# A change to a kernel

A Trainium2 kernel in raw Bass. Each change is traced through the code before it is run; then its result is given, and at the end why.

## The inputs

From the reference program:

~~~python
kernel_name = 'mk_dlrm_tower_d1_rec_r8_6bf48a'
~~~

The reference program's inputs, by name, type and shape:

~~~text
dense_ctx: float32 [512, 16]
ids: int32 [512, 39]
tbl_0: float32 [12500, 16]
tbl_1: float32 [1000, 16]
tbl_2: float32 [125000, 16]
tbl_3: float32 [1000, 16]
tbl_4: float32 [125000, 16]
tbl_5: float32 [12500, 16]
tbl_6: float32 [1000, 16]
tbl_7: float32 [125000, 16]
tbl_8: float32 [12500, 16]
tbl_9: float32 [1000, 16]
tbl_10: float32 [12500, 16]
tbl_11: float32 [125000, 16]
tbl_12: float32 [125000, 16]
tbl_13: float32 [125000, 16]
tbl_14: float32 [1250, 16]
tbl_15: float32 [1000, 16]
tbl_16: float32 [125000, 16]
tbl_17: float32 [1000, 16]
tbl_18: float32 [1250, 16]
tbl_19: float32 [12500, 16]
tbl_20: float32 [125000, 16]
tbl_21: float32 [12500, 16]
tbl_22: float32 [125000, 16]
tbl_23: float32 [125000, 16]
tbl_24: float32 [1000, 16]
tbl_25: float32 [1000, 16]
tbl_26: float32 [125000, 16]
tbl_27: float32 [1000, 16]
tbl_28: float32 [1250, 16]
tbl_29: float32 [125000, 16]
tbl_30: float32 [12500, 16]
tbl_31: float32 [125000, 16]
tbl_32: float32 [12500, 16]
tbl_33: float32 [12500, 16]
tbl_34: float32 [12500, 16]
tbl_35: float32 [125000, 16]
tbl_36: float32 [12500, 16]
tbl_37: float32 [12500, 16]
tbl_38: float32 [1000, 16]
W_top1: float32 [400, 512]
b_top1: float32 [512]
W_top2: float32 [512, 256]
b_top2: float32 [256]
W_top3: float32 [256, 1]
L0_rec_W0: float32 [128, 1521]
L0_rec_b0: float32 [128]
L0_rec_W1: float32 [128, 4992]
L0_rec_b1: float32 [128]
L0_rec_W2: float32 [128, 4992]
L0_rec_b2: float32 [128]
~~~

## The kernel

This version passes the check below.

~~~python
import concourse.bass as bass
from concourse import mybir
from contextlib import ExitStack
FP32 = mybir.dt.float32
FP32R = mybir.dt.float32r
INT32 = mybir.dt.int32
ALU = mybir.AluOpType
ACT = mybir.ActivationFunctionType
AX = mybir.AxisListType
B, F, D, H, CTX = 512, 39, 16, 128, 16
TOP1, TOP2 = 512, 256
BLOCK_B, MACRO_B, TILE_B = 128, 32, 8
BLOCKS = B // BLOCK_B
MACROS = BLOCK_B // MACRO_B
TILES = MACRO_B // TILE_B
COLS = MACRO_B * D
SHIFTS = (F + 1) // 2
STACK = 3
ROWS = STACK * F
GROUPS = -(-SHIFTS // STACK)
SHIFT = [[k + GROUPS * i for i in range(STACK)] for k in range(GROUPS)]
GROUP_ROWS = [F * sum(s < SHIFTS for s in SHIFT[k]) for k in range(GROUPS)]
XX_ROWS = ROWS + GROUPS - 1
Z_RING = 3
QUADS = 10
GATHERS = -(-MACRO_B // STACK)
GATHER_ROWS = [F * sum(c * GATHERS + g < MACRO_B for c in range(STACK)) for g in range(GATHERS)]
STAGE_COLS = [D * min(GATHERS, MACRO_B - c * GATHERS) for c in range(STACK)]
G_BATCH = [range(8, GATHERS), range(0, 3), range(3, 6), range(6, 8)]
G_AHEAD = [2, 3, 3, 3]
EMBS = 4
S_COLUMNS = 2
S_PAIR = [1 + 9 * k // 2 for k in range(GROUPS)]
S_ADD = [s + 6 for s in S_PAIR]
S_Z1 = 1
Q_X2 = 7
Q_LAYER2 = 4
S_Z3, S_Z3_STEP, S_Z3_OUT, S_H1, S_H2, S_Y = 15, 5, 23, 26, 31, 35
QUAD_J = [list(range(36, 39))] + [list(range(4 * q, 4 * q + 4)) for q in range(9)]
SLOTS = TILES * QUADS
RING = 5
GJ = F + 1
C1 = TOP1 // 128
C2 = TOP2 // 128
W1_PARTS = 3
TILES_BLOCK = MACROS * TILES
CHAIN_TILE = 20
A_TILE = 5
SUM_TILE = 3
def need(engine, sem, value):
    if isinstance(value, int) and value <= 0:
        return
    engine.wait_ge(sem, value)
def build(nc, table, ids, base_d, eye_d, w0_d, w1_d, w2_d, b1_d, cols_d, wt1_d, wt2_d, ctx_d, out):
    with ExitStack() as ctx:
        def sb(name, shape, dt=FP32):
            return ctx.enter_context(nc.sbuf_tensor(name, shape, dt))
        def bank(name):
            return ctx.enter_context(nc.psum_tensor(name, [128, 512], FP32))
        def sem(name):
            return ctx.enter_context(nc.semaphore(name))
        row_of = sb("row_of", [ROWS, MACROS * BLOCKS * GATHERS], INT32)
        base = sb("base", [ROWS, MACROS * BLOCKS * GATHERS], INT32)
        idx_all = sb("idx_all", [ROWS, MACROS * BLOCKS * GATHERS], INT32)
        emb = sb("emb", [ROWS, EMBS, GATHERS * D])
        xx = sb("xx", [XX_ROWS, 2, COLS])
        eye = sb("eye", [2 * F, 2 * F])
        w0 = sb("w0", [ROWS, GROUPS * H])
        w1h = sb("w1h", [H, F * H], FP32R)
        w1l = sb("w1l", [H, F * H], FP32R)
        w2 = sb("w2", [H, F, H])
        g_all = sb("g_all", [H, GJ, BLOCK_B])
        w1_raw = g_all[:, 0:F, :].rearrange("k j h -> k (j h)")
        b1 = sb("b1", [128, H])
        cols = sb("cols", [128, C1 + 2 * C2 + 2])
        b2d = sb("b2d", [128, 1])
        wt1 = sb("wt1", [128, 3, TOP1])
        wt1c = sb("wt1c", [CTX, TOP1])
        wt2 = sb("wt2", [128, C1, TOP2])
        ctxt = sb("ctxt", [CTX, B])
        fac_a = sb("fac_a", [ROWS, 2, COLS])
        fac_b = sb("fac_b", [ROWS, GROUPS, COLS])
        w0_parts = fac_b[:].rearrange("p k c -> p (k c)")[:, 0:2 * GROUPS * H].rearrange("p (a h) -> p a h", a=2)
        z0 = sb("z0", [ROWS, Z_RING, COLS])
        x1f = sb("x1f", [H, COLS])
        x1h = sb("x1h", [H, 2, COLS], FP32R)
        x1l = sb("x1l", [H, 2, COLS], FP32R)
        x0t = sb("x0t", [128, 2, TILES, GJ])
        bd = sb("bd", [128, 2, TILES, TILE_B, GJ])
        start = sb("start", [128, 2, 3, H])
        prod = sb("prod", [128, 2, 4, 4 * H])
        parts = sb("parts", [128, 2, 8, H])
        chain = parts[:, :, 0:4, :]
        prod_sum = parts[:, :, 4:8, :].rearrange("p t a h -> p t (a h)")
        x2t = sb("x2t", [128, 2, H])
        z1 = sb("z1", [H, B])
        z2 = sb("z2", [H, BLOCK_B])
        z3 = sb("z3", [H, BLOCK_B])
        h1 = sb("h1", [128, C1, BLOCK_B])
        h2 = sb("h2", [128, C2, BLOCK_B])
        y = sb("y", [1, B])
        bt1 = [cols[:, c:c + 1] for c in range(C1)]
        bt2 = [cols[:, C1 + c:C1 + c + 1] for c in range(C2)]
        wt3 = [cols[:, C1 + C2 + c:C1 + C2 + c + 1] for c in range(C2)]
        b0 = cols[:, C1 + 2 * C2:C1 + 2 * C2 + 1]
        b2 = cols[:, C1 + 2 * C2 + 1:C1 + 2 * C2 + 2]
        p_u = [bank(f"p_u{i}") for i in range(RING)]
        p_x1 = bank("p_x1")
        p_g = bank("p_g")
        p_tower = bank("p_tower")
        idx_in = sem("idx_in")
        eye_in = sem("eye_in")
        w0_in = sem("w0_in")
        w1_in = [sem(f"w1_in{i}") for i in range(W1_PARTS)]
        w2_in = sem("w2_in")
        b1_in = sem("b1_in")
        cols_in = sem("cols_in")
        tower_in = sem("tower_in")
        idx_made = sem("idx_made")
        gathered = [sem(f"gathered{i}") for i in range(EMBS)]
        ones_set = sem("ones_set")
        w0_summed = sem("w0_summed")
        w1h_made = sem("w1h_made")
        w1l_made = sem("w1l_made")
        b2d_made = sem("b2d_made")
        x0_in = sem("x0_in")
        xx_in = sem("xx_in")
        xt_full = sem("xt_full")
        x0t_made = sem("x0t_made")
        a_in = [sem("a_in0"), sem("a_in1")]
        b_in = [sem(f"b_in{k}") for k in range(GROUPS)]
        z0_made = sem("z0_made")
        l0_added = sem("l0_added")
        x1f_made = sem("x1f_made")
        x1h_made = sem("x1h_made")
        x1l_made = sem("x1l_made")
        z1_made = sem("z1_made")
        bd_cleared = sem("bd_cleared")
        bd_in = [sem("bd_in0"), sem("bd_in1")]
        u_full = sem("u_full")
        a_scaled = sem("a_scaled")
        chained = sem("chained")
        summed = sem("summed")
        x2_made = sem("x2_made")
        g_full = sem("g_full")
        g_kept = sem("g_kept")
        z3_full = sem("z3_full")
        z3_made = sem("z3_made")
        h1_full = sem("h1_full")
        h1_made = sem("h1_made")
        h2_full = sem("h2_full")
        h2_made = sem("h2_made")
        y_full = sem("y_full")
        y_made = sem("y_made")
        stored = sem("stored")
        block = ctx.enter_context(nc.Block())
        def over_blocks(body):
            for n in range(BLOCKS):
                body(n, n > 0, n < BLOCKS - 1)
        @block.sync
        def _(sp):
            def spread(M, par, first=False):
                e = M % EMBS
                sp.wait_ge(gathered[e], 16 * GATHERS * (M // EMBS + 1))
                at = 0
                for c in range(STACK):
                    sp.dma_start(xx[0:F, par, at:at + STAGE_COLS[c]],
                                 emb[c * F:(c + 1) * F, e, 0:STAGE_COLS[c]]).then_inc(x0_in, 16)
                    at += STAGE_COLS[c]
                sp.wait_ge(x0_in, 16 * STACK * (M + 1))
                for row in range(F, XX_ROWS, F):
                    rows = min(F, XX_ROWS - row)
                    sp.dma_start(xx[row:row + rows, par, :], xx[0:rows, par, :]).then_inc(xx_in, 16)
                sp.wait_ge(xx_in, 16 * STACK * (M + 1))
                for i in range(STACK):
                    row = -GROUPS * i % F
                    sp.dma_start(fac_a[i * F:(i + 1) * F, par, :], xx[row:row + F, par, :]).then_inc(a_in[par], 16)
                if first:
                    sp.wait_ge(w0_summed, 1)
                for k in range(GROUPS):
                    need(sp, z0_made, GROUPS * (M - 1) + k + 1)
                    sp.dma_start(fac_b[0:GROUP_ROWS[k], k, :], xx[k:k + GROUP_ROWS[k], par, :]).then_inc(b_in[k], 16)
            def place_bd(par):
                for b in range(TILE_B):
                    sp.dma_start(bd[b * D:(b + 1) * D, par, :, b, :], x0t[b * D:(b + 1) * D, par, :, :]
                                 ).then_inc(bd_in[par], 16)
            def body(n, has_prev, has_next):
                for m in range(MACROS):
                    M = n * MACROS + m
                    if has_next or m < MACROS - 2:
                        spread(M + 2, m % 2)
                    elif m < MACROS - 1:
                        sp.wait_ge(z0_made, GROUPS * (M + 2))
                    if has_next or m < MACROS - 1:
                        need(sp, g_full, TILES * M)
                        place_bd((m + 1) % 2)
            sp.dma_start(row_of[:], ids).then_inc(idx_in, 16)
            sp.dma_start(base[:], base_d).then_inc(idx_in, 16)
            sp.dma_start(eye[:], eye_d).then_inc(eye_in, 16)
            sp.dma_start(fac_b[:].rearrange("p k c -> p (k c)")[:, 0:2 * GROUPS * H], w0_d).then_inc(w0_in, 16)
            step = F * H // W1_PARTS
            for i in range(W1_PARTS):
                sp.dma_start(w1_raw[:, i * step:(i + 1) * step], w1_d[:, i * step:(i + 1) * step]).then_inc(w1_in[i], 16)
            sp.dma_start(cols[:], cols_d).then_inc(cols_in, 16)
            sp.dma_start(b1[:], b1_d).then_inc(b1_in, 16)
            spread(0, 0, first=True)
            spread(1, 1)
            sp.wait_ge(x0t_made, 1)
            sp.wait_ge(bd_cleared, 1)
            place_bd(0)
            sp.dma_start(w2[:].rearrange("k j h -> k (j h)"), w2_d).then_inc(w2_in, 16)
            sp.dma_start(wt1[:], wt1_d[0:3 * 128, :].rearrange("(c p) n -> p c n", p=128)).then_inc(tower_in, 16)
            sp.dma_start(wt1c[:], wt1_d[3 * 128:3 * 128 + CTX, :]).then_inc(tower_in, 16)
            sp.dma_start(wt2[:], wt2_d.rearrange("(c p) n -> p c n", p=128)).then_inc(tower_in, 16)
            sp.dma_start(ctxt[:], ctx_d).then_inc(tower_in, 16)
            over_blocks(body)
            sp.wait_ge(y_made, BLOCKS)
            sp.dma_start(out.rearrange("b a -> a b"), y[:]).then_inc(stored, 16)
            sp.wait_ge(stored, 16)
        @block.gpsimd
        def _(pool):
            def gather(M, g):
                rows, e, at = GATHER_ROWS[g], M % EMBS, GATHERS * M + g
                nc.gpsimd.indirect_dma_start(
                    out=emb[0:rows, e, g * D:(g + 1) * D], out_offset=None, in_=table,
                    in_offset=bass.IndirectOffsetOnAxis(ap=idx_all[0:rows, at:at + 1], axis=0)).then_inc(gathered[e], 16)
            def body(n, has_prev, has_next):
                for tt in range(TILES_BLOCK):
                    T = n * TILES_BLOCK + tt
                    p, m, t = tt % 2, tt // TILES, tt % TILES
                    pool.wait_ge(a_scaled, A_TILE * T + 3)
                    need(pool, x2_made, T - 1)
                    nc.gpsimd.tensor_tensor(out=prod_sum[:, p, :], in0=prod[:, p, 0, :], in1=prod[:, p, 1, :],
                                            op=ALU.add).then_inc(summed, 1)
                    for i in (2, 3):
                        pool.wait_ge(a_scaled, A_TILE * T + 2 + i)
                        pool.wait_ge(summed, SUM_TILE * T + i - 1)
                        nc.gpsimd.tensor_tensor(out=prod_sum[:, p, :], in0=prod_sum[:, p, :], in1=prod[:, p, i, :],
                                                op=ALU.add).then_inc(summed, 1)
                    gathers = G_BATCH[t] if has_next or m < MACROS - G_AHEAD[t] else ()
                    M = n * MACROS + m + G_AHEAD[t]
                    if 0 in gathers:
                        need(pool, x0_in, 16 * STACK * (M - EMBS + 1))
                    for g in gathers:
                        gather(M, g)
            pool.wait_ge(idx_made, 1)
            for M in (0, 1):
                for g in range(GATHERS):
                    gather(M, g)
            for g in range(8):
                gather(2, g)
            over_blocks(body)
        @block.scalar
        def _(act):
            def evac_x0t(M, pair, par):
                act.wait_ge(xt_full, M + 1)
                need(act, chained, CHAIN_TILE * TILES * (M - 1))
                need(act, a_scaled, A_TILE * TILES * (M - 1))
                need(act, bd_in[par], 16 * TILE_B * pair)
                nc.scalar.activation(x0t[:, par, :, 0:F],
                                     p_x1[:, 0:TILES * 2 * F].rearrange("p (t j) -> p t j", j=2 * F)[:, :, 0:F],
                                     ACT.Copy).then_inc(x0t_made, 1)
            def evac_x1(M):
                act.wait_ge(l0_added, GROUPS * (M + 1))
                need(act, z1_made, M)
                need(act, x1l_made, M)
                need(act, x1h_made, M)
                nc.scalar.activation(x1f[:], p_x1[:], ACT.Identity, bias=b0).then_inc(x1f_made, 1)
            def make_x1h(M, par):
                act.wait_ge(x1f_made, M + 1)
                need(act, u_full, SLOTS * (M - 1))
                nc.scalar.activation(x1h[:, par, :], x1f[:], ACT.Copy).then_inc(x1h_made, 1)
            def keep_g(T, tt):
                act.wait_ge(g_full, T + 1)
                nc.scalar.activation(g_all[:, :, TILE_B * tt:TILE_B * (tt + 1)],
                                     p_g[:, 0:TILE_B * GJ].rearrange("h (b j) -> h j b", j=GJ),
                                     ACT.Copy).then_inc(g_kept, 1)
            def scale_quad(T, tt, q):
                p, par, t = tt % 2, (tt // TILES) % 2, tt % TILES
                act.wait_ge(u_full, QUADS * T + q + 1)
                if q == 0:
                    need(act, chained, CHAIN_TILE * (T - 2) + 4)
                    dst = start[:, p].rearrange("p a h -> p (a h)")
                else:
                    need(act, summed, SUM_TILE * (T - 2) + 3)
                    dst = prod[:, p, q // 2 - 1, :]
                u = p_u[(QUADS * tt + q) % RING]
                for i, j in enumerate(QUAD_J[q]):
                    last = nc.scalar.activation(dst[:, i * H:(i + 1) * H], u[:, i * H:(i + 1) * H], ACT.Copy,
                                                scale=x0t[:, par, t, j:j + 1])
                last.then_inc(a_scaled, 1)
            def tower_z(n):
                act.wait_ge(g_kept, TILES_BLOCK * (n + 1))
                nc.scalar.activation(z2[:], g_all[:, F, :], ACT.Copy).then_inc(z3_made, 1)
                act.wait_ge(z3_full, n + 1)
                nc.scalar.activation(z3[:], p_tower[:, 0:BLOCK_B], ACT.Identity, bias=b2d[:]).then_inc(z3_made, 1)
            def tower_h1(n, p_h1):
                act.wait_ge(h1_full, n + 1)
                for c in range(C1):
                    nc.scalar.activation(h1[:, c, :], p_h1[:, c * BLOCK_B:(c + 1) * BLOCK_B], ACT.Relu,
                                         bias=bt1[c]).then_inc(h1_made, 1)
            def tower_h2(n):
                act.wait_ge(h2_full, n + 1)
                for c in range(C2):
                    nc.scalar.activation(h2[:, c, :], p_tower[:, c * BLOCK_B:(c + 1) * BLOCK_B], ACT.Relu,
                                         bias=bt2[c]).then_inc(h2_made, 1)
            def tower_y(n):
                act.wait_ge(y_full, n + 1)
                nc.scalar.activation(y[0:1, bass.ds(BLOCK_B * n, BLOCK_B)], p_tower[0:1, 0:BLOCK_B],
                                     ACT.Copy).then_inc(y_made, 1)
            def body(n, has_prev, has_next):
                for m in range(MACROS):
                    M = n * MACROS + m
                    prepares = has_next or m < MACROS - 1
                    act.wait_ge(x0t_made, M + 1)
                    for s in range(SLOTS):
                        tt = m * TILES + s // QUADS
                        q = s % QUADS
                        T = n * TILES_BLOCK + tt
                        if prepares and s == S_COLUMNS:
                            evac_x0t(M + 1, n * (MACROS // 2) + (m + 1) // 2, (m + 1) % 2)
                        if prepares and s == S_ADD[-1]:
                            evac_x1(M + 1)
                            make_x1h(M + 1, (m + 1) % 2)
                        if q == Q_LAYER2 and (has_prev or tt > 1):
                            if tt == 2:
                                need(act, z3_made, 2 * n)
                            keep_g(T - 2, (tt - 2) % TILES_BLOCK)
                        if has_prev and m == 0:
                            if s == S_Z3_OUT:
                                tower_z(n - 1)
                            if s == S_H1:
                                tower_h1(n - 1, p_tower)
                            if s == S_H2:
                                tower_h2(n - 1)
                            if s == S_Y:
                                tower_y(n - 1)
                        if q % 2 == 0:
                            scale_quad(T, tt, q)
            step = F * H // W1_PARTS
            for i in range(W1_PARTS):
                act.wait_ge(w1_in[i], 16)
                nc.scalar.activation(w1h[:, i * step:(i + 1) * step], w1_raw[:, i * step:(i + 1) * step],
                                     ACT.Copy).then_inc(w1h_made, 1)
            act.wait_ge(cols_in, 16)
            nc.scalar.mul(b2d[:], b2, float(D)).then_inc(b2d_made, 1)
            act.wait_ge(b2d_made, 1)
            act.wait_ge(ones_set, 1)
            evac_x0t(0, 0, 0)
            evac_x1(0)
            make_x1h(0, 0)
            act.wait_ge(w1l_made, W1_PARTS)
            over_blocks(body)
            n = BLOCKS - 1
            for tt in (TILES_BLOCK - 2, TILES_BLOCK - 1):
                keep_g(TILES_BLOCK * n + tt, tt)
            tower_z(n)
            tower_h1(n, p_u[0])
            tower_h2(n)
            tower_y(n)
        @block.vector
        def _(dve):
            def product(M, pair, par, k):
                rows = GROUP_ROWS[k]
                dve.wait_ge(a_in[par], 16 * STACK * (pair + 1))
                dve.wait_ge(b_in[k], 16 * (M + 1))
                need(dve, l0_added, GROUPS * M + max(k - Z_RING + 1, 0))
                nc.vector.tensor_tensor(out=z0[0:rows, k % Z_RING, :], in0=fac_b[0:rows, k, :], in1=fac_a[0:rows, par, :],
                                        op=ALU.mult).then_inc(z0_made, 1)
            def make_x1l(M, par):
                dve.wait_ge(x1h_made, M + 1)
                need(dve, u_full, SLOTS * (M - 1))
                nc.vector.tensor_tensor(out=x1l[:, par, :], in0=x1f[:], in1=x1h[:, par, :].bitcast(FP32),
                                        op=ALU.subtract).then_inc(x1l_made, 1)
            def sum_z1(M):
                dve.wait_ge(x1f_made, M + 1)
                nc.vector.tensor_reduce(out=z1[:, bass.ds(M * MACRO_B, MACRO_B)],
                                        in_=x1f[:].rearrange("h (b d) -> h b d", d=D),
                                        op=ALU.add, axis=AX.X).then_inc(z1_made, 1)
            def chain_quad(T, tt, q):
                p, par, t = tt % 2, (tt // TILES) % 2, tt % TILES
                k = q // 2
                dve.wait_ge(u_full, QUADS * T + q + 1)
                if k == 0:
                    dve.wait_ge(a_scaled, A_TILE * T + 1)
                    need(dve, x2_made, T - 1)
                u = p_u[(QUADS * tt + q) % RING]
                for i, j in enumerate(QUAD_J[q]):
                    if k == 0:
                        add = b1[:] if i == 0 else start[:, p, i - 1, :]
                    else:
                        add = chain[:, p, i, :]
                        dve.wait_ge(chained, CHAIN_TILE * T + 4 * (k - 1) + i + 1)
                    nc.vector.scalar_tensor_tensor(
                        out=chain[:, p, i, :], in0=u[:, i * H:(i + 1) * H], scalar=x0t[:, par, t, j:j + 1],
                        in1=add, op0=ALU.mult, op1=ALU.add).then_inc(chained, 1)
            def fold_x2(T, p):
                dve.wait_ge(chained, CHAIN_TILE * (T + 1))
                dve.wait_ge(summed, SUM_TILE * (T + 1))
                need(dve, g_full, T - 1)
                nc.vector.tensor_reduce(out=x2t[:, p, :], in_=parts[:, p].rearrange("p a h -> p h a"),
                                        op=ALU.add, axis=AX.X).then_inc(x2_made, 1)
            def body(n, has_prev, has_next):
                for m in range(MACROS):
                    M = n * MACROS + m
                    prepares = has_next or m < MACROS - 1
                    dve.wait_ge(x0t_made, M + 1)
                    for s in range(SLOTS):
                        tt = m * TILES + s // QUADS
                        q = s % QUADS
                        T = n * TILES_BLOCK + tt
                        if q == Q_X2 and (has_prev or tt > 0):
                            fold_x2(T - 1, (tt + 1) % 2)
                        if s == S_Z1:
                            sum_z1(M)
                        for k in range(GROUPS):
                            if prepares and s == S_PAIR[k]:
                                product(M + 1, n * (MACROS // 2) + (m + 1) // 2, (m + 1) % 2, k)
                        if prepares and s == S_ADD[-1] + 1:
                            make_x1l(M + 1, (m + 1) % 2)
                        if q % 2 == 1:
                            chain_quad(T, tt, q)
            dve.wait_ge(idx_in, 32)
            nc.vector.tensor_tensor(out=idx_all[:], in0=row_of[:], in1=base[:], op=ALU.add).then_inc(idx_made, 1)
            nc.vector.memset(bd[:], 0.0).then_inc(bd_cleared, 1)
            nc.vector.memset(x0t[:], 1.0).then_inc(ones_set, 1)
            dve.wait_ge(w0_in, 16)
            nc.vector.tensor_tensor(out=w0[:], in0=w0_parts[:, 0], in1=w0_parts[:, 1], op=ALU.add).then_inc(w0_summed, 1)
            step = F * H // W1_PARTS
            for i in range(W1_PARTS):
                dve.wait_ge(w1h_made, i + 1)
                nc.vector.tensor_tensor(out=w1l[:, i * step:(i + 1) * step], in0=w1_raw[:, i * step:(i + 1) * step],
                                        in1=w1h[:, i * step:(i + 1) * step].bitcast(FP32),
                                        op=ALU.subtract).then_inc(w1l_made, 1)
            dve.wait_ge(b1_in, 16)
            for k in range(GROUPS):
                product(0, 0, 0, k)
            make_x1l(0, 0)
            over_blocks(body)
            T = TILES_BLOCK * BLOCKS - 1
            fold_x2(T, T % 2)
        @block.tensor
        def _(pe):
            def columns_on_partitions(M, par):
                pe.wait_ge(xx_in, 16 * STACK * (M + 1))
                need(pe, x1f_made, M)
                for t in range(TILES):
                    last = nc.tensor.transpose(p_x1[:, t * 2 * F:(t + 1) * 2 * F],
                                               xx[0:2 * F, par, t * 128:(t + 1) * 128], eye[:])
                last.then_inc(xt_full, 1)
            def add_group(M, k):
                rows = GROUP_ROWS[k]
                if k == 0:
                    pe.wait_ge(x0t_made, M + 1)
                pe.wait_ge(z0_made, GROUPS * M + k + 1)
                nc.tensor.matmul(p_x1[:], w0[0:rows, k * H:(k + 1) * H], z0[0:rows, k % Z_RING, :],
                                 start=(k == 0), stop=(k == GROUPS - 1)).then_inc(l0_added, 1)
            def bank_free(T, q):
                T0, q0 = divmod(QUADS * T + q - RING, QUADS)
                if T0 < 0:
                    return
                if q0 % 2 == 0:
                    pe.wait_ge(a_scaled, A_TILE * T0 + q0 // 2 + 1)
                else:
                    pe.wait_ge(chained, CHAIN_TILE * T0 + 4 * (q0 // 2 + 1))
            def quad(T, tt, q):
                par, t = (tt // TILES) % 2, tt % TILES
                bank_free(T, q)
                js = QUAD_J[q]
                u = p_u[(QUADS * tt + q) % RING][:, 0:len(js) * H]
                xh = x1h[:, par, t * 128:(t + 1) * 128]
                xl = x1l[:, par, t * 128:(t + 1) * 128]
                wh = w1h[:, js[0] * H:(js[-1] + 1) * H]
                wl = w1l[:, js[0] * H:(js[-1] + 1) * H]
                nc.tensor.matmul(u, xh, wh, start=True, stop=False)
                nc.tensor.matmul(u, xh, wl, start=False, stop=False)
                nc.tensor.matmul(u, xl, wh, start=False, stop=True).then_inc(u_full, 1)
            def layer2(T, tt, pair, par):
                t, p = tt % TILES, tt % 2
                pe.wait_ge(x2_made, T + 1)
                pe.wait_ge(bd_in[par], 16 * TILE_B * (pair + 1))
                need(pe, g_kept, T)
                nc.tensor.matmul(p_g[:, 0:TILE_B * GJ], x2t[:, p, :], bd[:, par, t].rearrange("p b j -> p (b j)"),
                                 start=True, stop=True).then_inc(g_full, 1)
            def tower_z3(n, j0, j1):
                if j0 == 0:
                    pe.wait_ge(g_kept, TILES_BLOCK * (n + 1))
                    pe.wait_ge(w2_in, 16)
                for j in range(j0, j1):
                    last = nc.tensor.matmul(p_tower[:, 0:BLOCK_B], w2[:, j, :], g_all[:, j, :],
                                            start=(j == 0), stop=(j == F - 1))
                if j1 == F:
                    last.then_inc(z3_full, 1)
            def tower_1_early(n, p_h1):
                pe.wait_ge(tower_in, 64)
                pe.wait_ge(z1_made, MACROS * (n + 1))
                for c in range(C1):
                    o, h = p_h1[:, c * BLOCK_B:(c + 1) * BLOCK_B], slice(c * 128, (c + 1) * 128)
                    nc.tensor.matmul(o, wt1[:, 0, h], z1[:, bass.ds(BLOCK_B * n, BLOCK_B)], start=(c == 0), stop=False)
                    nc.tensor.matmul(o, wt1c[:, h], ctxt[:, bass.ds(BLOCK_B * n, BLOCK_B)], start=False, stop=False)
            def tower_1_late(n, p_h1):
                pe.wait_ge(z3_made, 2 * (n + 1))
                for c in range(C1):
                    o, h = p_h1[:, c * BLOCK_B:(c + 1) * BLOCK_B], slice(c * 128, (c + 1) * 128)
                    nc.tensor.matmul(o, wt1[:, 1, h], z2[:], start=False, stop=False)
                    last = nc.tensor.matmul(o, wt1[:, 2, h], z3[:], start=False, stop=(c == C1 - 1))
                last.then_inc(h1_full, 1)
            def tower_2(n):
                for i in range(C1):
                    pe.wait_ge(h1_made, C1 * n + i + 1)
                    for c in range(C2):
                        last = nc.tensor.matmul(p_tower[:, c * BLOCK_B:(c + 1) * BLOCK_B], wt2[:, i, c * 128:(c + 1) * 128],
                                                h1[:, i, :], start=(i == 0 and c == 0),
                                                stop=(i == C1 - 1 and c == C2 - 1))
                last.then_inc(h2_full, 1)
            def tower_3(n):
                pe.wait_ge(h2_made, C2 * (n + 1))
                for i in range(C2):
                    last = nc.tensor.matmul(p_tower[0:1, 0:BLOCK_B], wt3[i], h2[:, i, :], start=(i == 0), stop=(i == C2 - 1))
                last.then_inc(y_full, 1)
            def prepare(M, par, s):
                if s == S_COLUMNS:
                    columns_on_partitions(M, par)
                for k in range(GROUPS):
                    if s == S_ADD[k]:
                        add_group(M, k)
            def body(n, has_prev, has_next):
                for m in range(MACROS):
                    M = n * MACROS + m
                    pe.wait_ge(x1h_made, M + 1)
                    pe.wait_ge(x1l_made, M + 1)
                    for s in range(SLOTS):
                        tt = m * TILES + s // QUADS
                        q = s % QUADS
                        T = n * TILES_BLOCK + tt
                        if has_next or m < MACROS - 1:
                            prepare(M + 1, (m + 1) % 2, s)
                        if q == Q_LAYER2 and (has_prev or tt > 1):
                            mm = (tt - 2) // TILES
                            layer2(T - 2, (tt - 2) % TILES_BLOCK, n * (MACROS // 2) + mm // 2, mm % 2)
                        if has_prev and m == 0:
                            if S_Z3 <= s < S_Z3_OUT:
                                tower_z3(n - 1, S_Z3_STEP * (s - S_Z3), min(F, S_Z3_STEP * (s - S_Z3 + 1)))
                            if s == S_H1:
                                pe.wait_ge(z3_made, 2 * n)
                                tower_1_early(n - 1, p_tower)
                                tower_1_late(n - 1, p_tower)
                            if s == S_H2:
                                pe.wait_ge(h1_made, C1 * n)
                                tower_2(n - 1)
                            if s == S_Y:
                                tower_3(n - 1)
                        quad(T, tt, q)
            pe.wait_ge(eye_in, 16)
            pe.wait_ge(w0_summed, 1)
            columns_on_partitions(0, 0)
            for k in range(GROUPS):
                add_group(0, k)
            pe.wait_ge(w1l_made, W1_PARTS)
            over_blocks(body)
            n = BLOCKS - 1
            T = TILES_BLOCK * BLOCKS - 1
            pair = MACROS * BLOCKS // 2 - 1
            layer2(T - 1, TILES_BLOCK - 2, pair, 1)
            bank_free(T + 1, 0)
            tower_1_early(n, p_u[0])
            layer2(T, TILES_BLOCK - 1, pair, 1)
            tower_z3(n, 0, F)
            tower_1_late(n, p_u[0])
            tower_2(n)
            tower_3(n)
def kernel(**inputs):
    import numpy as np
    import concourse.bacc as bacc
    from concourse.bass_utils import run_bass_kernel_spmd
    x = {k: np.asarray(v) for k, v in inputs.items()}
    f32 = np.float32
    w0 = x["L0_rec_W0"].reshape(H, F, F)
    w0ab = np.zeros((STACK, F, 2, GROUPS, H), f32)
    for k in range(GROUPS):
        for i in range(STACK):
            a, b = (np.arange(F) - GROUPS * i) % F, (np.arange(F) + k) % F
            if SHIFT[k][i] < SHIFTS:
                w0ab[i, :, 0, k] = w0[:, a, b].T
            if 0 < SHIFT[k][i] < SHIFTS:
                w0ab[i, :, 1, k] = w0[:, b, a].T
    w0ab = w0ab.reshape(ROWS, 2 * GROUPS * H)
    w_j = {n: x[f"L0_rec_W{n}"].reshape(H, F, H).transpose(2, 1, 0).reshape(H, F * H) for n in (1, 2)}
    cols = np.concatenate([x["b_top1"].reshape(C1, 128).T, x["b_top2"].reshape(C2, 128).T,
                           x["W_top3"].reshape(C2, 128).T, x["L0_rec_b0"][:, None], x["L0_rec_b2"][:, None]], axis=1)
    sizes = [x[f"tbl_{f}"].shape[0] for f in range(F)]
    samples = np.pad(x["ids"].reshape(-1, MACRO_B, F), ((0, 0), (0, STACK * GATHERS - MACRO_B), (0, 0)))
    ids = samples.reshape(-1, STACK, GATHERS, F).transpose(1, 3, 0, 2).reshape(ROWS, -1)
    first_row = np.concatenate([[0], np.cumsum(sizes)[:-1]]).astype(np.int32)
    base = np.broadcast_to(np.tile(first_row, STACK)[:, None], ids.shape)
    arrays = {
        "table": np.concatenate([x[f"tbl_{f}"] for f in range(F)]),
        "ids": ids, "base": base,
        "eye": np.eye(2 * F, dtype=f32),
        "w0ab": w0ab, "w1": w_j[1], "w2": w_j[2],
        "b1": np.broadcast_to(x["L0_rec_b1"], (128, H)),
        "cols": cols, "wt1": x["W_top1"], "wt2": x["W_top2"], "ctx": x["dense_ctx"].T,
    }
    arrays = {k + "_in": np.ascontiguousarray(v) for k, v in arrays.items()}
    nc = bacc.Bacc("TRN2", target_bir_lowering=False, num_devices=1)
    def declare(name, a):
        return nc.dram_tensor(name, a.shape, mybir.dt.from_np(a.dtype), kind="ExternalInput").ap()
    args = [declare(name, a) for name, a in arrays.items()]
    out = nc.dram_tensor("out", (B, 1), FP32, kind="ExternalOutput").ap()
    build(nc, *args, out)
    result = run_bass_kernel_spmd(nc, [arrays], core_ids=[0])
    return result.results[0]["out"]
~~~

## The check

Each version is built for the chip and then run in the instruction-level simulator with its race detector on. The run must end, and the outputs must be finite and agree with the reference within bounds. A version can fail by a data race, a semaphore race, a deadlock, NaN or inf, wrong values, a read of memory that it has not written, or a refusal by the build. The simulator fills memory that was never written with NaN and refuses most reads of bytes that still belong to an earlier tile.

## Change 1, to the kernel above

~~~diff
--- before.py
+++ after.py
@@ -35,7 +35,8 @@
 S_Z1 = 1
 Q_X2 = 7
 Q_LAYER2 = 4
-S_Z3, S_Z3_STEP, S_Z3_OUT, S_H1, S_H2, S_Y = 15, 5, 23, 26, 31, 35
+S_Z3, S_Z3_STEP, S_Z3_OUT, S_H1, S_H2, S_Y = 15, 5, 23, 26, 31, 36
+HALF_B = TILE_B // 2
 QUAD_J = [list(range(36, 39))] + [list(range(4 * q, 4 * q + 4)) for q in range(9)]
 SLOTS = TILES * QUADS
 RING = 5
@@ -108,6 +109,7 @@
         p_x1 = bank("p_x1")
         p_g = bank("p_g")
         p_tower = bank("p_tower")
+        g_banks = (p_g, p_tower)
         idx_in = sem("idx_in")
         eye_in = sem("eye_in")
         w0_in = sem("w0_in")
@@ -272,9 +274,11 @@
                 nc.scalar.activation(x1h[:, par, :], x1f[:], ACT.Copy).then_inc(x1h_made, 1)
             def keep_g(T, tt):
                 act.wait_ge(g_full, T + 1)
-                nc.scalar.activation(g_all[:, :, TILE_B * tt:TILE_B * (tt + 1)],
-                                     p_g[:, 0:TILE_B * GJ].rearrange("h (b j) -> h j b", j=GJ),
-                                     ACT.Copy).then_inc(g_kept, 1)
+                for i in range(2):
+                    b = TILE_B * tt + HALF_B * i
+                    nc.scalar.activation(g_all[:, :, b:b + HALF_B],
+                                         g_banks[i][:, 0:HALF_B * GJ].rearrange("h (b j) -> h j b", j=GJ),
+                                         ACT.Copy).then_inc(g_kept, 1)
             def scale_quad(T, tt, q):
                 p, par, t = tt % 2, (tt // TILES) % 2, tt % TILES
                 act.wait_ge(u_full, QUADS * T + q + 1)
@@ -290,7 +294,7 @@
                                                 scale=x0t[:, par, t, j:j + 1])
                 last.then_inc(a_scaled, 1)
             def tower_z(n):
-                act.wait_ge(g_kept, TILES_BLOCK * (n + 1))
+                act.wait_ge(g_kept, 2 * TILES_BLOCK * (n + 1))
                 nc.scalar.activation(z2[:], g_all[:, F, :], ACT.Copy).then_inc(z3_made, 1)
                 act.wait_ge(z3_full, n + 1)
                 nc.scalar.activation(z3[:], p_tower[:, 0:BLOCK_B], ACT.Identity, bias=b2d[:]).then_inc(z3_made, 1)
@@ -479,13 +483,19 @@
                 t, p = tt % TILES, tt % 2
                 pe.wait_ge(x2_made, T + 1)
                 pe.wait_ge(bd_in[par], 16 * TILE_B * (pair + 1))
-                need(pe, g_kept, T)
-                nc.tensor.matmul(p_g[:, 0:TILE_B * GJ], x2t[:, p, :], bd[:, par, t].rearrange("p b j -> p (b j)"),
-                                 start=True, stop=True).then_inc(g_full, 1)
+                need(pe, g_kept, 2 * T)
+                for i in range(2):
+                    r = slice(64 * i, 64 * i + 64)
+                    last = nc.tensor.matmul(g_banks[i][:, 0:HALF_B * GJ], x2t[r, p, :],
+                                            bd[r, par, t, HALF_B * i:HALF_B * (i + 1)].rearrange("p b j -> p (b j)"),
+                                            start=True, stop=True, tile_position=(64 * i, 0))
+                last.then_inc(g_full, 1)
             def tower_z3(n, j0, j1):
                 if j0 == 0:
-                    pe.wait_ge(g_kept, TILES_BLOCK * (n + 1))
+                    pe.wait_ge(g_kept, 2 * TILES_BLOCK * (n + 1))
                     pe.wait_ge(w2_in, 16)
+                if j0 == 0 and n < BLOCKS - 1:
+                    pe.wait_ge(g_kept, 2 * (TILES_BLOCK * (n + 1)))
                 for j in range(j0, j1):
                     last = nc.tensor.matmul(p_tower[:, 0:BLOCK_B], w2[:, j, :], g_all[:, j, :],
                                             start=(j == 0), stop=(j == F - 1))
@@ -536,6 +546,12 @@
                         if has_next or m < MACROS - 1:
                             prepare(M + 1, (m + 1) % 2, s)
                         if q == Q_LAYER2 and (has_prev or tt > 1):
+                            if has_prev and m == 0 and s > S_Z3_OUT:
+                                pe.wait_ge(z3_made, 2 * n)
+                            if has_prev and m == 0 and s > S_H2:
+                                pe.wait_ge(h2_made, C2 * n)
+                            if has_prev and m == 1  and s < QUADS:
+                                pe.wait_ge(y_made, n)
                             mm = (tt - 2) // TILES
                             layer2(T - 2, (tt - 2) % TILES_BLOCK, n * (MACROS // 2) + mm // 2, mm % 2)
                         if has_prev and m == 0:
@@ -543,12 +559,14 @@
                                 tower_z3(n - 1, S_Z3_STEP * (s - S_Z3), min(F, S_Z3_STEP * (s - S_Z3 + 1)))
                             if s == S_H1:
                                 pe.wait_ge(z3_made, 2 * n)
+                                pe.wait_ge(g_kept, 2 * (TILES_BLOCK * n + 1))
                                 tower_1_early(n - 1, p_tower)
                                 tower_1_late(n - 1, p_tower)
                             if s == S_H2:
                                 pe.wait_ge(h1_made, C1 * n)
                                 tower_2(n - 1)
                             if s == S_Y:
+                                pe.wait_ge(g_kept, 2 * (TILES_BLOCK * n + 2))
                                 tower_3(n - 1)
                         quad(T, tt, q)
             pe.wait_ge(eye_in, 16)
~~~

### Trace

1. Hunks in order.
   - Constants: `S_Y` moves from 35 to 36 and `HALF_B` = 4 is added.
   - `g_banks = (p_g, p_tower)` names two existing banks.
   - `keep_g` makes two ScalarE reads, one per bank, each adding 1 to `g_kept`.
   - `tower_z` waits for doubled `g_kept`.
   - `layer2` becomes two 64-row matmuls into `g_banks[i][:, 0:160]`, with one `g_full` increment on the last.
   - `tower_z3` waits for doubled `g_kept`, plus one more wait.
   - The PE body gains waits on `z3_made`, `h2_made` and `y_made` before `layer2`, and waits on `g_kept` before the tower at `S_H1` and `S_Y`.

2. Sizes: BLOCKS = 4, MACROS = 4, TILES = 4, TILES_BLOCK = 16, SLOTS = 40, GJ = 40, C1 = 4, C2 = 2, GROUPS = 7. `S_ADD` is [7, 11, 16, 20, 25, 29, 34].

3. Does splitting K keep the values? `place_bd` writes sample b at partitions 16b..16b+15, block b, and `memset(bd[:], 0.0)` clears the rest. Rows 0-63 therefore hold samples 0-3 and rows 64-127 hold samples 4-7. The slice `bd[r, par, t, 4i:4i+4]` is [64, 4, 40], which flattens to 160 columns. The dropped products were all with zero. `keep_g` places bank i at `b = 8*tt + 4*i`, and its view [128, 40, 4] matches `g_all[:, :, b:b+4]`. The values agree.

4. Operand legality. Both operands of matmul i start at partition 64i, the output starts at partition 0, and `tile_position=(64*i, 0)` matches that. The Trainium skill's TensorE page ties the tile row to the SBUF start partition and the tile column to the PSUM start, at 0/32/64/96. K = 64, M = 128, N = 160 fits one bank. The builder's handling of the keyword without a size is not printed, so some doubt stays there. The two row tiles write different banks, so the rule against two row tiles in one bank × quadrant is met within the pair.

5. Does one `g_full` increment cover both matmuls? It sits on the i = 1 matmul. The Trainium skill's TensorE page says matmuls complete in program order, row-tiled ones included, so the i = 0 result has landed too. `x2t` reuse in `fold_x2` and `bd` reuse in `place_bd` still wait on `g_full` with the same count, one per tile.

6. Count of `g_kept`: after `keep_g(T)` it is 2(T+1). `layer2(T)` needs 2T, meaning both reads of tile T-1 are done. T = 0 needs nothing. T = 30 needs 60 and T = 63 needs 126. `tower_z(n)` and `tower_z3(n, 0, ..)` wait for 32(n+1), which is `keep_g(16n+15)`. The extra wait in `tower_z3` repeats the same value. No stale single count remains among the printed waits on `g_kept`.

7. Sharing of `p_tower` in block n ≥ 1, macro 0, taken for n = 1.
   - s = 4: `layer2(14)`; s = 14: `layer2(15)`. At s = 15, `tower_z3(0, 0, 5)` waits `g_kept` ≥ 32, so the reads of tile 15 are over.
   - s = 15..22: z3 accumulates, with j 35..38 at s = 22. Does a `layer2` clear its bits midway? The `q == 4` slots are 14 and 24, so none falls inside the group.
   - s = 24 > 23: PE waits `z3_made` ≥ 2, so ScalarE has evacuated z3 before `layer2(16)` writes.
   - s = 26: PE waits `g_kept` ≥ 34, which is `keep_g(16)`. The early and late h1 matmuls then run in one unbroken group.
   - s = 31: PE waits `h1_made` ≥ 4, then `tower_2` runs.
   - s = 34 > 31: PE waits `h2_made` ≥ 2 before `layer2(17)`.
   - s = 36: PE waits `g_kept` ≥ 36, which is `keep_g(17)`, then `tower_3` writes row 0.
   - macro 1, s = 4: PE waits `y_made` ≥ 1 before `layer2(18)`.
   Each change of owner has a wait on ScalarE's completed read. For n = 3 the values are 6, 98, 12, 6, 100 and 3, with the same producers. These waits also separate the 64-row tile's write from full-height tower writes in the same bank.

8. Would S_Y at 36 leave the old slot 35 read too early? ScalarE uses the same constant: `tower_y` at s = 36 waits `y_full`. The read at s = 36 follows `keep_g(17)` at s = 34.

9. Can the new waits close a cycle? PE at s = 24 needs `tower_z(0)`, which ScalarE reaches at s = 23 with `z3_full` raised at PE s = 22 and quads through 22 issued. PE at s = 26 needs ScalarE s = 24, whose `g_full` came from PE s = 24. PE at s = 34 needs `tower_h2` at s = 31, and `h2_full` came from PE s = 31. PE at s = 36 needs ScalarE past s = 34, where `evac_x1` waits the seventh `add_group`; PE issues that in `prepare` before `layer2` at s = 34. It also needs `z1_made` from VectorE s = 1 and `x1l_made` of the current macro, both earlier. Macro 1 at s = 4 needs ScalarE s = 36 of macro 0, whose `y_full` is behind. Every need points backward.

10. `g_all` overwrite: `keep_g(16n)` writes samples 0-7 while z3 of the former block might read them. ScalarE has already passed `z3_full` in `tower_z` and `need(act, z3_made, 2 * n)` at tt = 2, which closes both readers. The two writes of one `keep_g` are disjoint columns.

11. Block 0 has no tower, so `p_tower` carries only `layer2` results. In the tail, `layer2(62)` needs 124 from `keep_g(61)`, done in the loop. `tower_1_early` uses `p_u[0]`, so it does not meet `layer2(63)`, which needs 126 from the tail's first `keep_g`. `tower_z3(3, 0, 39)` waits 128. `tower_1_late` waits `z3_made` ≥ 8 before `tower_2` reuses `p_tower`. No first read lacks a writer.

12. Weighing: no fault appears in values, order or progress. The riskiest new access is `layer2(16n+1)` writing `p_tower` at s = 34 while h2 might still be read there, and `pe.wait_ge(h2_made, C2 * n)` closes it. The leftover risk is a builder rule on `tile_position`. The forecast is a pass.

Verdict before the run: it passes the check (chance of passing: 89 in 100).

### Result

The version passed the check. It also gave the right result on a Trainium2 chip.

## Why change 1 passed

A near version failed with a data race:

~~~text
PsumBankConflict: PSUM bank conflict (core 0): Activation READ(p_tower) and the earlier PE WRITE(p_tower) both use PSUM bank 7, partitions 0-31, and nothing orders them: the earlier instruction is PE instruction #700 and engine Activation is only synchronized with PE instructions through #688.
Prior Instruction I-8631 :  PE Matmult out=[dt.float32@p_tower_set+256:[[512, 128], [1, 128]]] in=[dt.float32@z1_set:[[512, 128], [1, 128]], dt.float32@wt1_set+256:[[1536, 128], [1, 128]]] start_tensor_calc=False stop_tensor_calc=False tile_size=(128, 128) tile_position=(0, 0) 
[cut]
~~~

From that version to this one:

~~~diff
--- before.py
+++ after.py
@@ -560,4 +560,5 @@
                             if s == S_H1:
                                 pe.wait_ge(z3_made, 2 * n)
+                                pe.wait_ge(g_kept, 2 * (TILES_BLOCK * n + 1))
                                 tower_1_early(n - 1, p_tower)
                                 tower_1_late(n - 1, p_tower)
@@ -566,4 +567,5 @@
                                 tower_2(n - 1)
                             if s == S_Y:
+                                pe.wait_ge(g_kept, 2 * (TILES_BLOCK * n + 2))
                                 tower_3(n - 1)
                         quad(T, tt, q)
~~~

`p_tower` now carries both the second half of `layer2` and the tower of the previous block, so each handover needs PE to know that ScalarE has finished reading.

The easiest place to break is `s == S_H1` (26). `layer2(16n)` writes `p_tower` at s = 24. The existing `pe.wait_ge(z3_made, 2 * n)` covers only `tower_z`, which ScalarE runs at s = 23, before its `keep_g` at s = 24. `bank_free` for the quad at s = 25 reaches back only to the quad at s = 20. The line that holds is `pe.wait_ge(g_kept, 2 * (TILES_BLOCK * n + 1))`: 34 for n = 1, reached only after both reads of `keep_g(16)`.

The near version lacks that line. Its message names PE #700 writing `p_tower_set+256` from `z1_set` and `wt1_set+256`, which is `tower_1_early(0, p_tower)` with c = 2. The Activation read is likely the `g_banks[1]` read of `keep_g(16)`, since ScalarE was synchronized only through PE #688.

The wait for `2 * (TILES_BLOCK * n + 2)` at `S_Y` guards `keep_g(16n+1)` against `tower_3` in the same way; its removal alone was not run. The rule, from the message and the Trainium skill's PSUM page, is that two engines may not touch one bank and quadrant unordered.

The trace in hindsight. Step 7 decided it. It walks every change of owner of `p_tower` in the loop and names the two `g_kept` waits (34 and 36 for n = 1, 98 and 100 for n = 3) that the near version lacks. Step 9 shows that they close no cycle. Step 12 ranked the `h2_made` handover as riskiest, while the near run failed at the `S_H1` one, which step 7 had closed. The pass settles step 4's doubt about `tile_position=(64*i, 0)` given without a size: the build accepts it, and the chip run gave the right result.

To carry over. When a PSUM bank gains a second use between the stages of an existing one, check at each handover that the writer waits for the other engine's latest read of that bank, since a wait on an earlier read by that engine does not cover it.
